# A change to a kernel

A Trainium2 kernel in raw Bass. Each change is traced through the code before it is run; then its result is given, and at the end why.

## The inputs

From the reference program:

~~~python
kernel_name = 'mk_seq_postln_d1_jaxref_r8_d7ed37'
~~~

The reference program's inputs, by name, type and shape:

~~~text
L0_attn_x: float32 [4, 1024, 128]
L0_attn_W_in: float32 [128, 416]
L0_attn_conv_k: float32 [4, 1, 160]
L0_attn_theta: float32 [1, 1, 32, 4, 8]
L0_attn_decay_slopes: float32 [28]
L0_attn_anchor_slopes: float32 [4]
L0_attn_score_scale: float32 [32]
L0_attn_W_re: float32 [4, 4]
L0_attn_W_im: float32 [4, 4]
L0_attn_norm_scale: float32 [8]
L0_attn_W_out: float32 [128, 128]
L0_ffn_router_w: float32 [8, 128]
L0_ffn_w_fc: float32 [8, 512, 128]
L0_ffn_w_proj: float32 [8, 128, 512]
L0_ffn_shared_fc: float32 [512, 128]
L0_ffn_shared_proj: float32 [128, 512]
~~~

## The kernel

This version passes the check below. Parts that the changes do not touch are left out, as marked.

~~~python
from collections import namedtuple
from contextlib import ExitStack
import concourse.bass as bass
from concourse import mybir
ALU = mybir.AluOpType
ACT = mybir.ActivationFunctionType
AX = mybir.AxisListType
F32 = mybir.dt.float32
F32R = mybir.dt.float32r
I32 = mybir.dt.int32
U32 = mybir.dt.uint32
P = 128
D = 128
B, L = 4, 1024
TPB = L // P
NT = B * TPB
# ... lines 17 to 23 left out
E, FF = 8, 512
FC = FF // P
NE = E + 1
GT = 4
# ... lines 28 to 31 left out
NG = NT // GT
NTOK = B * L
SG = NG // 2
# ... lines 35 to 57 left out
def build(nc, x, x_T, w_mem, w_query, consts, dist, tabs, W_out, router_T, w_up, w_down, out):
    with ExitStack() as c:
# ... lines 60 to 69 left out
        w2 = sb("w2", [P, NE, FC, D])
# ... lines 71 to 87 left out
        def _(sp):
            mem.sync(sp)
            mem.background(sp, dis.sync)
            rou.sync(sp)
            fin.sync(sp)
# ... lines 93 to 179 left out
def memory(nc, outer, once, x_T, w_mem, w_query, consts_d, dist_d, tabs, W_out, router_T, x,
           x_tok, y_all, ident, tri, rows, w_out, routerT, table):
    with ExitStack() as c:
# ... lines 183 to 186 left out
        def sem(name):
            return outer.enter_context(nc.semaphore("memory_" + name))
# ... lines 189 to 199 left out
        sp = sb("sp", [P, 8])
# ... lines 201 to 270 left out
        PART = CHUNKS[0][1]
        PARTS = L // PART
        z_at = [nsum[:, n * 512:n * 512 + HALO + PART] for n in range(PARTS)]
# ... lines 274 to 295 left out
        def background(s, weights):
            s.wait_ge(blanked, 1)
            expert, filled = 0, 0
            for i in range(GT, NT):
# ... lines 300 to 304 left out
                elif expert < NE:
# ... lines 306 to 312 left out
        def scalar(act, tail):
# ... lines 314 to 355 left out
            nc.scalar.activation(sp[:, 1:2], sp[:, 0:1], ACT.Exp).then_inc(soft_exp, 1)
# ... lines 357 to 396 left out
        def gpsimd(pool, tail):
# ... lines 398 to 408 left out
            ex, zt, z2, acc = sp[:, 1:2], sp[:, 3:4], sp[:, 4:5], sp[:, 5:6]
# ... lines 410 to 412 left out
            link(nc.gpsimd.tensor_scalar(acc, z2, 1.0 / 17, 1.0 / 15, ALU.mult, ALU.add))
            for k in (13, 11, 9, 7, 5, 3, 1):
                link(nc.gpsimd.tensor_scalar(acc, acc, z2, 1.0 / k, ALU.mult, ALU.add))
            link(nc.gpsimd.tensor_scalar(acc, acc, zt, 2.0, ALU.mult, ALU.mult))
            nc.gpsimd.tensor_scalar(sp[:, 7:8], acc, sp[:, 6:7], -1.0, ALU.add, ALU.mult).then_inc(soft_done, 1)
# ... lines 418 to 428 left out
            nc.gpsimd.tensor_tensor(wq[:], wq[:], wq_t[:], ALU.add).then_inc(wq_made, 1)
# ... lines 430 to 437 left out
            def carry(i):
# ... lines 439 to 442 left out
                pool.dma_start(feat[0:1, i % U].rearrange("p h c -> p (h c)"), last_rows[32 * b + 31:32 * b + 32, :],
                               accum_op=ALU.add).then_inc(carried[b], 16)
# ... lines 445 to 458 left out
        def tensor(pe, tail):
# ... lines 460 to 500 left out
            def queries(n):
# ... lines 502 to 505 left out
                elif n in (3, 6):
# ... lines 507 to 513 left out
            def phases(i):
# ... lines 515 to 517 left out
                elif i == 1 or b == 0:
# ... lines 519 to 521 left out
                for g in range(GK):
                    v = slice(g * KG, (g + 1) * KG)
# ... lines 524 to 550 left out
            for n in range(1, PARTS):
# ... lines 552 to 560 left out
            for i in range(NT):
# ... lines 562 to 568 left out
                if i == 0:
                    pe.wait_ge(z_read, PARTS)
# ... lines 571 to 581 left out
                elif i in (4, 10):
                    turn_den(i // 10)
                tail(i)
        def vector(dve, tail):
# ... lines 586 to 602 left out
            link(nc.vector.tensor_scalar(sp[:, 2:3], slope, -1.0, None, ALU.mult))
            nc.vector.tensor_tensor(sp[:, 0:1], slope, sp[:, 2:3], ALU.min).then_inc(soft_in, 1)
# ... lines 605 to 609 left out
            link(nc.vector.tensor_scalar(sp[:, 3:4], sp[:, 1:2], 2.0, None, ALU.add))
            nc.vector.tensor_scalar(sp[:, 6:7], slope, 0.0, None, ALU.max)
            nc.vector.reciprocal(sp[:, 4:5], sp[:, 3:4]).then_inc(soft_inv, 1)
            def filtered(n):
# ... lines 614 to 616 left out
                for t in range(1, TAPS):
                    ins = nc.vector.scalar_tensor_tensor(v, z_at[n][:, t:t + PART], taps[:, t:t + 1], v, ALU.mult, ALU.add)
# ... lines 619 to 621 left out
            def decayed(n):
# ... lines 623 to 629 left out
                nc.vector.scalar_tensor_tensor(lp[:, a:e], dist[:, a:e], sp[:, 7:8], lp[:, a:e], ALU.mult, ALU.add
                                               ).then_inc(lp_ready, 1)
            def denominators(h):
                cols = slice(h * HL, (h + 1) * HL)
# ... lines 634 to 636 left out
                nc.vector.tensor_tensor_scan(den[:, cols], one_row[:], pT[:, cols],
                                             den[:, HL - 1:HL] if h else 0.0, ALU.mult, ALU.add).then_inc(den_done, 1)
# ... lines 639 to 649 left out
            def fraction(i):
                dve.wait_ge(rnd_done, i + 1)
                v = feat[:, i % U, 0]
                nc.vector.scalar_tensor_tensor(v, v, -ROUND, ph[:], ALU.add, ALU.subtract).then_inc(frac_done, 1)
# ... lines 654 to 668 left out
            def reduce(i):
# ... lines 670 to 673 left out
                nc.vector.tensor_reduce(y_raw[:, j % 2, b, :], products(i)[:, 0:2].rearrange("p h (c m) -> p c h m", m=M),
                                        AX.XY, ALU.add).then_inc(red_done, 1)
# ... lines 676 to 692 left out
            for i in range(NT):
# ... lines 694 to 708 left out
                elif i == NT - B + 1:
# ... lines 710 to 721 left out
def dispatch(nc, outer, early, mem, x_tok, y_all, ident, tri, rows, w_out, routerT, w_up, w_down, w1, w2,
# ... lines 723 to 726 left out
    with ExitStack() as c:
# ... lines 728 to 731 left out
        def sem(name):
            return outer.enter_context(nc.semaphore("dispatch_" + name))
# ... lines 734 to 744 left out
        shid = sb("shid", [P, 2, FC, GT * P])
# ... lines 746 to 776 left out
        up_done = sem("up_done")
        rel_done = sem("rel_done")
        hid_done = sem("hid_done")
# ... lines 780 to 785 left out
        def group(g):
            return slice(g * GT, (g + 1) * GT)
        def sync(sp, e):
            arrived = shared_in if e == E else experts_in
            sp.dma_start(w1[:, e], w_up[:, e]).then_inc(arrived, 16)
            sp.dma_start(w2[:, e], w_down[:, e]).then_inc(arrived, 16)
        def tensor(pe):
# ... lines 793 to 842 left out
            def total():
                pe.wait_ge(seen_done, NG + 1)
                pe.wait_ge(slot_done, NG)
                nc.tensor.matmul(pr[:, GT * E:], ones_r[:], seen[:, NG % 2], start=True, stop=True).then_inc(total_done, 1)
            def up(g, q):
                n = g * FC + q
# ... lines 849 to 853 left out
                nc.tensor.matmul(sph[q % 2][:], w1[:, E, q * P:(q + 1) * P],
                                 x1T[:, g % XR].rearrange("p t c -> p (t c)"), start=True, stop=True
                                 ).then_inc(up_done, 1)
            def down(g, t):
                if t == 0:
                    pe.wait_ge(hid_done, g * FC + FC)
                    if g >= 2:
                        pe.wait_ge(added, g - 1)
                for q in range(FC):
                    last = nc.tensor.matmul(spo[g % 2][:, t * D:(t + 1) * D], shid[:, g % 2, q, t * P:(t + 1) * P],
                                            w2[:, E, q, :], start=(q == 0), stop=(q == FC - 1))
                if t == GT - 1:
                    last.then_inc(down_done, 1)
            def tail(i):
# ... lines 868 to 870 left out
                elif i == NT - 3:
                    turn_y(1)
                elif i == NT - 2:
# ... lines 874 to 876 left out
                elif i == NT - 1:
                    pe.wait_ge(ones_set, 1)
                    rank(0)
            def rest():
# ... lines 881 to 903 left out
                for g in range(2, NG):
                    if g + 2 < NG:
                        project(g + 2)
                    up(g, 0)
                    if g + 1 < NG:
                        turn_x(g + 1)
                    up(g, 1)
                    if g + 1 < NG:
# ... lines 912 to 914 left out
                    if g + 1 < NG:
# ... lines 916 to 921 left out
                    if g + 3 < NG:
                        turn_y(g + 3)
                    down(g - 1, 3)
                for t in range(GT):
                    down(NG - 1, t)
            return tail, rest
        def scalar(act):
# ... lines 929 to 943 left out
            def keep_x(g):
                act.wait_ge(xT_done, g + 1)
                if g >= XR:
                    act.wait_ge(up_done, (g - XR + 1) * FC)
                nc.scalar.copy(x1T[:, g % XR].rearrange("p t c -> p (t c)"), px[:]).then_inc(xT_kept, 1)
            def slope(g):
                act.wait_ge(gap_done, g + 1)
                nc.scalar.activation(ratio[:], gap[:], ACT.Tanh, scale=0.5).then_inc(ratio_done, 1)
            def weigh(g):
                act.wait_ge(ratio_done, g + 1)
                nc.scalar.activation(xrow[:, 0, group(g), D + 1], ratio[:], ACT.Copy, scale=0.5, bias=0.5)
                nc.scalar.activation(xrow[:, 1, group(g), D + 1], ratio[:], ACT.Copy, scale=-0.5, bias=0.5
                                     ).then_inc(weight_done, 1)
            def relu(g, q):
                n = g * FC + q
                act.wait_ge(up_done, n + 1)
                if n >= 2:
                    act.wait_ge(hid_done, n - 1)
                nc.scalar.activation(srel[:, q % 2, :], sph[q % 2][:], ACT.Relu).then_inc(rel_done, 1)
            def square(g, q):
                act.wait_ge(rel_done, g * FC + q + 1)
                if g >= 2:
                    act.wait_ge(down_done, g - 1)
                nc.scalar.activation(shid[:, g % 2, q, :], srel[:, q % 2, :], ACT.Square).then_inc(hid_done, 1)
            def tail(i):
                if i in (12, 20):
                    silu(i // 8 - 1)
                if i == NT - 4:
                    keep_y(0)
                if i == NT - 3:
                    for g in range(2, NG - 2):
                        silu(g)
                    nc.scalar.copy(tri_r[:], tri[:])
                    nc.scalar.activation(ones_r[:], tri[:], ACT.Copy, bias=1.0, scale=0.0).then_inc(ones_set, 1)
                    keep_y(1)
            def rest():
                keep_x(0)
                second_row(0)
                slope(0)
                weigh(0)
                keep_y(2)
                for g in range(NG):
                    if g == 1:
                        keep_x(2)
                    relu(g, 0)
                    if 1 < g < NG - 1:
                        keep_x(g + 1)
                    square(g, 0)
                    if 0 < g < NG - 1:
                        second_row(g + 1)
                    relu(g, 1)
                    if g == 0:
                        keep_x(1)
                    square(g, 1)
                    if g == 0:
                        second_row(1)
                    if 1 < g < NG - 1:
                        slope(g + 1)
                        weigh(g + 1)
                    relu(g, 2)
                    square(g, 2)
                    if g < 2:
                        slope(g + 1)
                        weigh(g + 1)
                    elif g == 4:
                        silu(7)
                    relu(g, 3)
                    square(g, 3)
                    if g == 2:
                        silu(6)
                    if g + 3 < NG:
                        keep_y(g + 3)
            return tail, rest
        def gpsimd(pool):
            def inverse_root(g):
                pool.wait_ge(var_done, g + 1)
                nc.gpsimd.tensor_tensor(root[:], var[:], minus_half[:], ALU.pow).then_inc(root_done, 1)
            def scatter(g):
                pool.wait_ge(row_done, g + 1)
                pool.wait_ge(weight_done, g + 1)
                pool.wait_ge(slot_done, g + 1)
                if g == 0:
                    pool.wait_ge(mem.table_set, 16 * mem.fills)
                for t in range(GT):
                    if t == 2 and g + 2 in POWERS:
# ... lines 1029 to 1035 stand in the diff
                        ).then_inc(sent[r], 16)
            def tail(i):
                if i >= NT - 2:
                    inverse_root(i - (NT - 2))
            def rest():
                for g in range(NG):
                    scatter(g)
            return tail, rest
        def vector(dve):
            cnt = [0]
            def link(ins):
                cnt[0] += 1
                ins.then_inc(chain, 1)
                dve.wait_ge(chain, cnt[0])
            def constants():
                dve.wait_ge(mem.later_in, 48)
                nc.vector.memset(minus_half[:], -0.5)
                nc.vector.tensor_scalar(seen[:].rearrange("p s e -> p (s e)"), rows[:, 0:2 * E], 0.0, None, ALU.mult
                                        ).then_inc(seen_done, 1)
                nc.vector.tensor_scalar(off[:], iota8, float(REGION), -1.0, ALU.mult, ALU.add)
                nc.vector.tensor_scalar(steps[:, 0], rows[:, 0:MOST], float(ROWS), float(ROWS), ALU.mult, ALU.add)
                nc.vector.tensor_scalar(steps[:, 1], rows[:, 0:MOST], float(P), None, ALU.mult)
                nc.vector.memset(one8[:], 1.0)
                link(nc.vector.memset(used[:], 0.0))
            def tokens():
                for r in range(2):
                    last = nc.vector.tensor_scalar(xrow[:, r, :, D:D + 1].bitcast(U32), token.unsqueeze(2),
                                                   float(r * NTOK), None, ALU.add)
                link(last)
            def residual(g):
                dve.wait_ge(proj_done, g + 1)
                if g:
                    dve.wait_ge(x1_done, g)
                else:
                    dve.wait_ge(mem.x_tok_in, 16 * B)
                link(nc.vector.tensor_tensor(res[:].rearrange("p t c -> p (t c)"), pb[:],
                                             x_tok[:, group(g), :].rearrange("p t c -> p (t c)"), ALU.add))
                for t in range(GT):
                    last = nc.vector.bn_stats(stats[:, t, :], res[:, t, :])
                link(last)
                for t in range(GT):
                    last = nc.vector.bn_aggr(mv[:, t, :], stats[:, t, :])
                link(last)
                nc.vector.tensor_scalar(var[:], mv[:, :, 1], EPS, None, ALU.add).then_inc(var_done, 1)
            def normalise(g):
                dve.wait_ge(var_done, g + 1)
                if g in POWERS:
                    dve.wait_ge(root_done, POWERS.index(g) + 1)
                else:
                    link(nc.vector.tensor_scalar(bits[:], var[:].bitcast(I32), 1, None, ALU.logical_shift_right))
                    link(nc.vector.tensor_scalar(root[:].bitcast(I32), bits[:], -1.0, float(ROOT_SEED), ALU.mult, ALU.add))
                for n in range(1 if g in POWERS else STEPS):
                    link(nc.vector.tensor_tensor(newton[:, 0], var[:], root[:], ALU.mult))
                    link(nc.vector.scalar_tensor_tensor(newton[:, 1], newton[:, 0], -0.5, root[:], ALU.mult, ALU.mult))
                    link(nc.vector.scalar_tensor_tensor(root[:], newton[:, 1], 1.5, root[:], ALU.add, ALU.mult))
                for t in range(GT):
                    last = nc.vector.tensor_scalar(xrow[:, 0, g * GT + t, 0:D], res[:, t, :], mv[:, t, 0:1],
                                                   root[:, t:t + 1], ALU.subtract, ALU.mult)
                last.then_inc(x1_done, 1)
            def choose(g):
                dve.wait_ge(log_done, g + 1)
                nc.vector.tensor_copy(lg[:].rearrange("p t e -> p (t e)"), pl).then_inc(log_kept, 1)
                dve.wait_ge(log_kept, g + 1)
                for t in range(GT):
                    last = nc.vector.max(best[:, t, :], lg[:, t, :])
                link(last)
                nc.vector.tensor_tensor(gap[:], best[:, :, 0], best[:, :, 1], ALU.subtract).then_inc(gap_done, 1)
                for t in range(GT):
                    last = nc.vector.max_index(which[:, t, :], best[:, t, :], lg[:, t, :])
                link(last)
                hv = hot[:, g % 2]
                link(nc.vector.tensor_tensor(hv, iota8.unsqueeze(1).unsqueeze(1).broadcast_to([P, 2, GT, E]),
                                             which[:, :, 0:2].rearrange("p t r -> p r t").unsqueeze(3)
                                             .broadcast_to([P, 2, GT, E]), ALU.is_equal))
                nc.vector.tensor_tensor(sel[:, g % 2], hv[:, 0], hv[:, 1], ALU.add).then_inc(sel_done, 1)
            def count(g):
                dve.wait_ge(sel_done, g + 1)
                link(nc.vector.tensor_reduce(part[:], sel[:, g % 2].bitcast(F32).rearrange("p t e -> p e t"), AX.X,
                                             ALU.add))
                nc.vector.tensor_tensor(seen[:, (g + 1) % 2], seen[:, g % 2].bitcast(F32), part[:], ALU.add
                                        ).then_inc(seen_done, 1)
            def place(g):
                dve.wait_ge(rank_done, g + 1)
                link(nc.vector.tensor_tensor(base[:], pr[:, 0:GT * E].rearrange("p (t e) -> p t e", e=E),
                                             off[:].unsqueeze(1).broadcast_to([P, GT, E]), ALU.add))
                link(nc.vector.tensor_tensor(hit[:], base[:].unsqueeze(1).broadcast_to([P, 2, GT, E]), hot[:, g % 2],
                                             ALU.mult))
                link(nc.vector.tensor_reduce(spot[:], hit[:], AX.X, ALU.add))
                nc.vector.tensor_copy(slot[:, :, group(g)], spot[:]).then_inc(slot_done, 1)
            def add_shared(g):
                dve.wait_ge(down_done, g + 1)
                nc.vector.tensor_tensor(y_all[:, group(g), :], spo[g % 2][:].rearrange("p (t c) -> p t c", c=D),
                                        xrow[:, 0, group(g), 0:D], ALU.add).then_inc(added, 1)
            def table_of_tiles():
# ... lines 1130 to 1133 left out
                link(nc.vector.tensor_reduce(whole[:, 0], fills[:], AX.X, ALU.add))
                link(nc.vector.tensor_tensor_scan(whole[:, 1], one8[:], whole[:, 0], 0.0, ALU.mult, ALU.add))
                link(nc.vector.tensor_scalar(stride[:], whole[:, 0], float(-ROWS), float(REGION), ALU.mult, ALU.add))
                link(nc.vector.tensor_tensor(past[:], rows[:, 0:FULL].unsqueeze(2).broadcast_to([P, FULL, E]),
                                             whole[:, 1].unsqueeze(1).broadcast_to([P, FULL, E]), ALU.is_ge))
                link(nc.vector.tensor_reduce(owner[:], past[:], AX.X, ALU.add))
                link(nc.vector.tensor_tensor(past[:], past[:], stride[:].unsqueeze(1).broadcast_to([P, FULL, E]),
                                             ALU.mult))
                link(nc.vector.tensor_reduce(moved[:], past[:], AX.X, ALU.add))
                nc.vector.tensor_scalar(expert[:, 0:FULL], owner[0:1, :], float(E - 1), None, ALU.min)
                nc.vector.scalar_tensor_tensor(start[:, 0:FULL], rows[0:1, 0:FULL], float(ROWS), moved[0:1, :], ALU.mult,
                                               ALU.add).then_inc(tabled, 1)
            def table_of_halves():
# ... lines 1147 to 1151 left out
                link(nc.vector.scalar_tensor_tensor(left[:], used[:, 0, 0:E], float(-ROWS), n_e, ALU.mult, ALU.add))
                link(nc.vector.tensor_tensor(fills[:], left[:].unsqueeze(2).broadcast_to([P, E, MOST]),
                                             steps[:, 1].unsqueeze(1).broadcast_to([P, E, MOST]), ALU.is_gt))
                link(nc.vector.tensor_reduce(halves[:, 0], fills[:], AX.X, ALU.add))
                link(nc.vector.tensor_tensor_scan(halves[:, 1], one8[:], halves[:, 0], 0.0, ALU.mult, ALU.add))
                link(nc.vector.tensor_tensor(stride[:], used[:, 0, 1:E + 1], used[:, 0, 0:E], ALU.subtract))
                link(nc.vector.tensor_scalar(stride[:], stride[:], float(ROWS), float(REGION), ALU.mult, ALU.add))
                link(nc.vector.scalar_tensor_tensor(stride[:], halves[:, 0], float(-P), stride[:], ALU.mult, ALU.add))
# ... lines 1160 to 1165 left out
                link(nc.vector.tensor_reduce(owner[:, 0:n], pv, AX.X, ALU.add))
                link(nc.vector.tensor_tensor(pv, pv, stride[:].unsqueeze(1).broadcast_to([P, n, E]), ALU.mult))
                link(nc.vector.tensor_reduce(moved[:, 0:n], pv, AX.X, ALU.add))
                link(nc.vector.tensor_scalar(moved[:, 0:n], moved[:, 0:n], base0[:], None, ALU.add))
                nc.vector.tensor_scalar(expert[:, FULL:], owner[0:1, 0:n], float(E - 1), None, ALU.min)
                nc.vector.scalar_tensor_tensor(start[:, FULL:], rows[0:1, 0:n], float(P), moved[0:1, 0:n], ALU.mult,
                                               ALU.add).then_inc(tabled, 1)
            def tail(i):
                if i == 0:
                    constants()
                elif i == NT - 4:
                    tokens()
                    residual(0)
                elif i == NT - 3:
                    normalise(0)
                elif i == NT - 2:
                    residual(1)
                    choose(0)
            def rest(reduce, invert, scale_last):
                place(0)
                count(0)
                normalise(1)
                residual(2)
                choose(1)
                normalise(2)
# ... lines 1191 to 1193 left out
                for g in range(1, NG - 1):
                    choose(g + 1)
                    if g + 2 < NG:
# ... lines 1197 to 1199 left out
                    if g + 2 < NG:
                        normalise(g + 2)
# ... lines 1202 to 1208 left out
                add_shared(NG - 2)
                table_of_halves()
                add_shared(NG - 1)
# ... lines 1212 to 1214 left out
def routed(nc, outer, dis, ident, w1, w2, expert, start, table, pick_dram):
# ... lines 1216 to 1218 left out
    with ExitStack() as c:
# ... lines 1220 to 1223 left out
        def sem(name):
            return outer.enter_context(nc.semaphore("routed_" + name))
# ... lines 1226 to 1228 left out
        w2c = sb("w2c", [P, U, FC, D])
        rel = sb("rel", [P, 2, 2 * ROWS])
        hid = sb("hid", [P, 2, FC * ROWS])
        ob = sb("ob", [P, U, HALVES, D])
        ph = [ps(f"ph{i}", [P, FC * ROWS]) for i in range(2)]
        ps("unused", [P, FC * P])
        po = ps("po", [P, FC * P])
        px = ps("px", [P, FC * P])
# ... lines 1237 to 1241 left out
        up_done = sem("up_done")
        rel_done = sem("rel_done")
        hid_done = sem("hid_done")
# ... lines 1245 to 1260 left out
        def sync(sp):
            sp.wait_ge(dis.tabled, 1)
            def load(t, u):
                if t == FULL:
                    sp.wait_ge(dis.tabled, 2)
                first = sp.value_load(start[0:1, t:t + 1], min_val=0, max_val=TABLE - ROWS)
                if t == 0:
                    for r in range(2):
                        sp.wait_ge(dis.sent[r], 16 * NT)
                if not early(t, XU):
                    sp.wait_ge(scattered[u], passes(t - XU))
                n = height(t)
                sp.dma_start(xg[:, t % XU, 0:n], table[bass.ds(first, n * P), :].rearrange("(h p) c -> p h c", p=P)
# ... lines 1274 to 1284 left out
        def tensor(pe):
# ... lines 1286 to 1292 left out
            def up(t, u):
# ... lines 1294 to 1297 left out
                per = FC // height(t)
                for q in range(FC):
# ... lines 1300 to 1303 left out
                    if q % per == per - 1:
                        last.then_inc(up_done, 1)
            def down(t, u):
                s = u % 2
                pe.wait_ge(hid_done, parts(t + 1))
# ... lines 1309 to 1311 left out
                for h in range(height(t)):
                    for q in range(FC):
                        last = nc.tensor.matmul(po[:, h * D:(h + 1) * D],
                                                hid[:, s, q * n + h * P:q * n + (h + 1) * P],
                                                w2c[:, u, q, :], start=(q == 0), stop=(q == FC - 1))
# ... lines 1317 to 1319 left out
                turn(1, 1)
                up(0, 0)
            def body(t, u):
                if not beyond(t, 1):
                    up(t + 1, (u + 1) % U)
                if not beyond(t, 2):
                    turn(t + 2, (u + 2) % U)
                down(t, u)
            tiles(front, body)
        def scalar(act):
            def keep_x(t, u):
                act.wait_ge(turned, t + 1)
                if not early(t, 2):
                    act.wait_ge(up_done, parts(t - 1))
                n = height(t) * P
                nc.scalar.copy(xs[:, u % 2, 0:n], px[:, 0:n]).then_inc(x_kept, 1)
            def rectified(t, u):
                s = u % 2
                for n in range(parts(t), parts(t + 1)):
                    o = (n - parts(t)) * FC * P
                    act.wait_ge(up_done, n + 1)
                    if n >= 2:
                        act.wait_ge(hid_done, n - 1)
                    nc.scalar.activation(rel[:, n % 2, :], ph[s][:, o:o + FC * P], ACT.Relu).then_inc(rel_done, 1)
            def squared(t, u):
                s = u % 2
                for n in range(parts(t), parts(t + 1)):
                    o = (n - parts(t)) * FC * P
                    act.wait_ge(rel_done, n + 1)
                    if o == 0 and not early(t, 2):
                        act.wait_ge(down_done, t - 1)
                    nc.scalar.activation(hid[:, s, o:o + FC * P], rel[:, n % 2, :], ACT.Square).then_inc(hid_done, 1)
            def front():
                keep_x(0, 0)
                keep_x(1, 1)
                rectified(0, 0)
                squared(0, 0)
            def body(t, u):
                if not beyond(t, 1):
                    rectified(t + 1, (u + 1) % U)
                if not beyond(t, 2):
                    keep_x(t + 2, (u + 2) % U)
                if not beyond(t, 1):
                    squared(t + 1, (u + 1) % U)
            tiles(front, body)
        def vector(dve):
            dve.wait_ge(dis.tabled, 1)
            dve.wait_ge(dis.experts_in, 32 * E)
            def weights(t, u):
                if t == FULL:
                    dve.wait_ge(dis.tabled, 2)
                e = dve.value_load(expert[0:1, t:t + 1], min_val=0, max_val=E - 1)
                if not early(t, U):
                    dve.wait_ge(down_done, t - U + 1)
                nc.vector.tensor_copy(w1c[:, u], w1[:, bass.ds(e, 1), :].rearrange("p o f -> p (o f)"))
                nc.vector.tensor_copy(w2c[:, u], w2[:, bass.ds(e, 1)].rearrange("p o c d -> p (o c) d")
                                      ).then_inc(w_ready, 1)
            def front():
                for t in range(3):
                    weights(t, t)
            def body(t, u):
                if not beyond(t, 3):
                    weights(t + 3, (u + 3) % U)
                dve.wait_ge(down_done, t + 1)
                if not early(t, U):
                    dve.wait_ge(scattered[u], passes(t - U))
                for h in range(height(t)):
                    last = nc.vector.tensor_scalar(ob[:, u, h, :], po[:, h * D:(h + 1) * D], xg[:, t % XU, h, D + 1:D + 2],
                                                   None, ALU.mult)
                last.then_inc(kept, 1)
            tiles(front, body)
        return RoutedStage(sync=sync, scalar=scalar, gpsimd=gpsimd, tensor=tensor, vector=vector,
                           scattered=[(scattered[t % U], passes(t)) for t in range(TILES - U, TILES)],
                           x_kept=x_kept, rel_done=rel_done, banks=parts(TILES), kept=kept)
def finish(nc, outer, rou, ident, y_all, eps, warm, pick_dram, out):
    with ExitStack() as c:
        def sb(name, shape, dt=F32):
            return c.enter_context(nc.sbuf_tensor("finish_" + name, shape, dt))
        def sem(name):
            return outer.enter_context(nc.semaphore("finish_" + name))
# ... lines 1400 to 1406 stand in the diff
        std = sb("std", [P, NG, GT])
        rstd = sb("rstd", [P, NG, GT])
        shift = sb("shift", [P, NG, GT])
        xo = sb("xo", [P, NG, GT, D])
# ... lines 1411 to 1417 stand in the diff
        rstd_done = sem("rstd_done")
        shift_done = sem("shift_done")
        act_done = sem("act_done")
        dve_done = sem("dve_done")
        eps_set = sem("eps_set")
        stored = sem("stored")
        def bank(n):
            return both[n % NG]
        def sync(sp):
            for scattered, count in rou.scattered:
                sp.wait_ge(scattered, count)
            def load(g):
                for r in range(2):
                    sp.dma_start(pick[:, r, g * GT:(g + 1) * GT, :],
                                 pick_dram[r * NTOK:(r + 1) * NTOK, :].rearrange("(p t) d -> p t d", p=P)
                                 [:, g * GT:(g + 1) * GT, :]).then_inc(picked[g][r], 16)
            def store(n):
                g, ts = PARTS[n]
                if n in BY_DVE:
                    sp.wait_ge(dve_done, BY_DVE.index(n) + 1)
                else:
                    sp.wait_ge(act_done, n + 1 - sum(d < n for d in BY_DVE))
                sp.dma_start(out[ts.start:ts.stop, g * P:(g + 1) * P, :].rearrange("b p d -> p b d"),
                             xo[:, g, ts.start:ts.stop]).then_inc(stored, 16)
            for g in range(NG):
                load(g)
            for n in range(len(PARTS)):
                store(n)
            sp.wait_ge(stored, 16 * len(PARTS))
        def tensor(pe):
            def shared(n):
                g, ts = PARTS[n]
                nc.tensor.matmul(bank(n)[:, ts.start * D:ts.stop * D], ident[:],
                                 y_all[:, g * GT + ts.start:g * GT + ts.stop, :].rearrange("p t d -> p (t d)"),
# ... lines 1452 to 1466 stand in the diff
            pe.wait_ge(rou.x_kept, TILES)
            shared(6)
            pe.wait_ge(rou.rel_done, rou.banks)
            for g in range(4):
                shared(g)
            pe.wait_ge(rou.kept, TILES)
            shared(5)
            for n in range(len(PARTS)):
                if n == 5:
                    pe.wait_ge(act_done, 1)
                    shared(NG)
                picks(n)
        def scalar(act):
            def root(n):
                g, ts = PARTS[n]
                act.wait_ge(var_done, n + 1)
                nc.scalar.activation(std[:, g, ts.start:ts.stop], mv[:, g, ts.start:ts.stop, 1], ACT.Sqrt, bias=eps[:]
                                     ).then_inc(std_done, 1)
            def normalise(n, ts):
                g = PARTS[n][0]
                act.wait_ge(shift_done, n + 1)
                for t in ts:
                    last = nc.scalar.activation(xo[:, g, t, :], bank(n)[:, t * D:(t + 1) * D], ACT.Identity,
                                                bias=shift[:, g, t:t + 1], scale=rstd[:, g, t:t + 1])
                if ts[-1] == PARTS[n][1][-1]:
                    last.then_inc(act_done, 1)
            act.wait_ge(eps_set, 1)
            nc.scalar.activation(warm[:], eps[:], ACT.Sqrt)
            for n in range(AS_THEY_COME):
                root(n)
                normalise(n, (0, 1, 2, 3))
            root(AS_THEY_COME)
            for n in range(AS_THEY_COME, NG - 1):
                normalise(n, (0, 1))
                root(n + 1)
                normalise(n, (2, 3))
# ... lines 1503 to 1513 stand in the diff
                g, ts = PARTS[n]
                dve.wait_ge(both_done, n + 1)
                for t in ts:
                    last = nc.vector.bn_stats(stats[:, g, t, :], bank(n)[:, t * D:(t + 1) * D])
                last.then_inc(stats_done, 1)
                dve.wait_ge(stats_done, n + 1)
                for t in ts:
                    last = nc.vector.bn_aggr(mv[:, g, t, :], stats[:, g, t, :])
                last.then_inc(var_done, 1)
            def invert(n):
                g, ts = PARTS[n]
                v = slice(ts.start, ts.stop)
                dve.wait_ge(std_done, n + 1)
                dve.wait_ge(var_done, n + 1)
                nc.vector.reciprocal(rstd[:, g, v], std[:, g, v]).then_inc(rstd_done, 1)
# ... lines 1529 to 1536 stand in the diff
                last.then_inc(dve_done, 1)
            for n in range(AS_THEY_COME + 1):
                measure(n)
                invert(n)
            measure(AS_THEY_COME + 1)
            for n in range(AS_THEY_COME + 1, len(PARTS)):
                if n + 1 < len(PARTS):
# ... lines 1544 to 1550 stand in the diff
    import concourse.bacc as bacc
    from concourse import mybir as mb
    from concourse.bass_utils import run_bass_kernel_spmd as run
    nc = bacc.Bacc("TRN2", target_bir_lowering=False, num_devices=1)
    def flat(name):
        return np.asarray(inputs["L0_attn_" + name], np.float32)
    def ffn(name):
        return np.asarray(inputs["L0_ffn_" + name], np.float32)
    x, W_in, conv = flat("x"), flat("W_in"), flat("conv_k")[:, 0]
    consts = np.zeros((P, NCONST), np.float32)
    consts[:, 0] = np.tile(np.concatenate([flat("decay_slopes"), flat("anchor_slopes")]), B)
    consts[:, 1] = np.tile(flat("score_scale"), B)
    consts[:, 2:6] = np.tile(conv[:, KH:KH + K].T, (B, 1))
    consts[:, 6:14] = flat("norm_scale")
    consts[:, 14:18] = np.diagonal(flat("W_re"))
    consts[:, 18:22] = np.diagonal(flat("W_im"))
    consts[:, 22:38] = np.tile(flat("theta").reshape(GK, KG, M).transpose(1, 0, 2).reshape(KG, GK * M), (2, 1))
    consts[:, 38:102] = np.tile(np.eye(KG), (2, 1))
    consts[:, 102:] = conv[:, 0:KH].reshape(TAPS * KH)
    pos = np.arange(L)
    tabs = np.zeros((P, 2 * P + P + NT), np.float32)
    tabs[:, 0:P] = np.eye(P)
    tabs[:, P:2 * P] = np.triu(np.ones((P, P)))
    tabs[:, 2 * P:3 * P] = np.arange(P)
    tabs[:, 3 * P:] = NT * np.arange(P)[:, None] + np.arange(NT)
    up = np.concatenate([ffn("w_fc"), ffn("shared_fc")[None]])
    down = np.concatenate([ffn("w_proj"), ffn("shared_proj")[None]])
    arrays = {
        "x": x,
        "x_T": x.transpose(2, 0, 1),
        "w_mem": W_in[:, 0:KH + K],
        "w_query": W_in[:, KH + K:].reshape(D, KQ * HM, 2).transpose(0, 2, 1),
        "consts": consts,
        "dist": np.stack([(L - 1 - pos) if k % K < K - 4 else pos for k in range(P)]),
        "tabs": tabs,
        "W_out": flat("W_out"),
        "router_T": ffn("router_w").T,
        "w_up": up.transpose(2, 0, 1),
        "w_down": down.reshape(NE, D, FC, P).transpose(3, 0, 2, 1),
    }
    arrays = {n: np.ascontiguousarray(a, np.float32) for n, a in arrays.items()}
    args = [nc.dram_tensor(n, a.shape, mb.dt.float32, kind="ExternalInput").ap() for n, a in arrays.items()]
    out = nc.dram_tensor("out", (B, L, D), mb.dt.float32, kind="ExternalOutput").ap()
    build(nc, *args, out)
    r = run(nc, [arrays], core_ids=[0])
    return r.results[0]["out"]
~~~

## The check

Each version is built for the chip and then run in the instruction-level simulator with its race detector on. The run must end, and the outputs must be finite and agree with the reference within bounds. A version can fail by a data race, a semaphore race, a deadlock, NaN or inf, wrong values, a read of memory that it has not written, or a refusal by the build. The simulator fills memory that was never written with NaN and refuses most reads of bytes that still belong to an earlier tile.

## Change 1, to the kernel above

~~~diff
--- before.py
+++ after.py
@@ -1029,7 +1029,8 @@
                         inverse_root(g + 2)
                     n = g * GT + t
                     for r in range(2):
-                        pool.wait_ge(hid_done if r else up_done, g * FC + t + 1)
+                        if n:
+                            pool.wait_ge(hid_done if r else up_done, g * FC + t + 1)
                         nc.gpsimd.indirect_dma_start(
                             out=table, in_=xrow[:, r, n, :], in_offset=None,
                             out_offset=bass.IndirectOffsetOnAxis(ap=slot[:, r, n:n + 1], axis=0)
@@ -1400,7 +1401,6 @@
         AS_THEY_COME = 1
         PARTS = [(g, range(GT)) for g in range(NG - 1)] + [(NG - 1, range(0, 2)), (NG - 1, range(2, GT))]
         BY_DVE = (NG,)
-        BY_POOL = (3, 4, 5, 6)
         pick = sb("pick", [P, 2, NT, D])
         stats = sb("stats", [P, NG, GT, 6])
         mv = sb("mv", [P, NG, GT, 2])
@@ -1411,7 +1411,6 @@
         both = [c.enter_context(nc.psum_tensor(f"finish_both{g}", [P, GT * D], F32)) for g in range(NG)]
         picked = [[sem(f"picked{g}_{r}") for r in range(2)] for g in range(NG)]
         both_done = sem("both_done")
-        pooled = sem("pooled")
         stats_done = sem("stats_done")
         var_done = sem("var_done")
         std_done = sem("std_done")
@@ -1452,15 +1451,11 @@
                                  start=True, stop=False)
             def picks(n):
                 g, ts = PARTS[n]
-                if g in BY_POOL:
-                    pe.wait_ge(pooled, BY_POOL.index(g) + 1)
-                last_r = 0 if g in BY_POOL else 1
-                for r in range(last_r + 1):
-                    if g not in BY_POOL:
-                        pe.wait_ge(picked[g][r], 16)
+                for r in range(2):
+                    pe.wait_ge(picked[g][r], 16)
                     last = nc.tensor.matmul(bank(n)[:, ts.start * D:ts.stop * D], ident[:],
                                             pick[:, r, g * GT + ts.start:g * GT + ts.stop, :].rearrange("p t d -> p (t d)"),
-                                            start=False, stop=(r == last_r))
+                                            start=False, stop=(r == 1))
                 last.then_inc(both_done, 1)
             shared(4)
             shared(7)
@@ -1503,11 +1498,7 @@
             root(NG)
             normalise(NG - 1, (0, 1))
         def gpsimd(pool):
-            for n, g in enumerate(BY_POOL):
-                for r in range(2):
-                    pool.wait_ge(picked[g][r], 16)
-                v = slice(g * GT, (g + 1) * GT)
-                nc.gpsimd.tensor_tensor(pick[:, 0, v, :], pick[:, 0, v, :], pick[:, 1, v, :], ALU.add).then_inc(pooled, 1)
+            return
         def vector(dve):
             nc.vector.memset(eps[:], EPS).then_inc(eps_set, 1)
             def measure(n):
@@ -1529,8 +1520,8 @@
                 dve.wait_ge(rstd_done, n + 1)
                 nc.vector.scalar_tensor_tensor(shift[:, g, v], mv[:, g, v, 0], -1.0, rstd[:, g, v], ALU.mult, ALU.mult
                                                ).then_inc(shift_done, 1)
-            def normalise(n):
-                g, ts = PARTS[n]
+            def normalise(n, ts):
+                g = PARTS[n][0]
                 for t in ts:
                     last = nc.vector.tensor_scalar(xo[:, g, t, :], bank(n)[:, t * D:(t + 1) * D], mv[:, g, t, 0:1],
                                                    rstd[:, g, t:t + 1], ALU.subtract, ALU.mult)
@@ -1544,7 +1535,7 @@
                     measure(n + 1)
                 invert(n)
                 if n in BY_DVE:
-                    normalise(n)
+                    normalise(n, PARTS[n][1])
         return FinishStage(sync=sync, scalar=scalar, gpsimd=gpsimd, tensor=tensor, vector=vector)
 def kernel(**inputs):
     import numpy as np
~~~

### Trace

1. The diff, in order.
- Hunk 1: in `scatter(g)`, the `pool.wait_ge(hid_done if r else up_done, ...)` becomes conditional on `n`. It touches the POOL queue, the reads of `xrow[:, r, 0, :]` and `slot[:, r, 0:1]`, and the writes to `table`.
- Hunk 2: the `BY_POOL` tuple goes.
- Hunk 3: the semaphore `pooled` goes.
- Hunk 4: `picks(n)` waits on `picked[g][0]` and `picked[g][1]` and issues two matmuls for every group. It touches `pick`, the `both` banks and `both_done`.
- Hunk 5: the POOL additions into `pick[:, 0, v, :]` go, and `gpsimd` returns.
- Hunks 6 and 7: the Vector `normalise` takes `ts` as an argument, with one call site.

2. Constants. P=128 and L=1024 give TPB=8 and NT=32. GT=4 gives NG=8, and FC=4. So `n = g*4 + t` runs from 0 to 31 and is zero only at g=0, t=0. The two waits that vanish are `up_done >= 1` (r=0) and `hid_done >= 1` (r=1). At n=1 the waits are `>= 2` as before, at n=16 `>= 17`, at n=31 `>= 32`. Both counters reach NG*FC = 32.

3. Did `up_done >= 1` carry the only order for the data of tile 0? Each part of the row is taken in turn.
- Columns 0:D of `xrow[:, 0, 0]` come from `normalise(0)` on Vector, which ends in `last.then_inc(x1_done, 1)`.
- Columns 0:D of row set 1 come from `second_row(0)`, whose body is left out; `row_done >= 1` is still waited for.
- Column D+1 comes from `weigh(0)`, whose last ACTIVATE increments `weight_done`. ScalarE is a strict FIFO queue, and the r=0 write is in front of the incrementing one.
- Column D comes from `tokens()`, which ends in `link(last)`, so Vector itself waits for it.

4. The path for the first item needs checking without `up_done`. In the ScalarE `rest()`, `keep_x(0)` begins with `act.wait_ge(xT_done, g + 1)`. Its producer is `turn_x(0)` on PE, which transposes the normalised rows; its lines are not printed. After it come `second_row(0)`, `slope(0)` and `weigh(0)`. Any use by ScalarE of those rows is behind that wait, and POOL then waits for both `row_done` and `weight_done`. The old `up_done >= 1` rested on the same transpose through `x1T`, so it added no writer of `xrow`. `pool.wait_ge(row_done, g + 1)` and its neighbour hold the order.

5. Index operand and destination. `slot[:, :, group(0)]` is written by `tensor_copy` in `place(0)` with `.then_inc(slot_done, 1)`, and POOL waits `slot_done >= 1`. The initial fills of `table` are DMAs, and `pool.wait_ge(mem.table_set, 16 * mem.fills)` stands before the t loop at g=0, outside the new condition. The DMA page asks for the full completion count before a dependent DMA is issued, and that is what this wait takes.

6. Could the first scatter now overlap a later write of its source? After tile 0 is weighted, the printed writers of `xrow` address other groups: `normalise(1)` writes tiles 4 to 7, `weigh(1)` likewise. `add_shared` only reads. `slot` columns are per group too. Nothing overwrites tile 0 during a longer or earlier flight.

7. Semaphore effects of hunk 1. `sent[r]` still gets 32 increments of 16, and the reader waits for `16 * NT`. A wait has been taken out, so no new cycle can form there. `inverse_root(2)` at t=2, if 2 is in `POWERS`, still comes after the n=1 waits and has its own `var_done >= 3`.

8. Hunks 2, 3 and 5: names. `BY_POOL` and `pooled` are locals of `finish`, whose body is fully printed between listing and diff. Their uses were in `picks` and `gpsimd`, all changed; no name is left dangling. `gpsimd(pool)` with a bare `return` is valid, and `FinishStage(... gpsimd=gpsimd ...)` still has its field. The build loses one semaphore and no SBUF tensor, so addresses in SBUF do not move.

9. Hunk 4, who fills `pick`? `load(g)` issues one DMA per r, each `.then_inc(picked[g][r], 16)`, on a semaphore of its own. Each therefore has one increment source and cannot be met by a different transfer. PE waits for 16 on both. For g=3, formerly the POOL sum was read from set 0; now sets 0 and 1 are both raw. With the POOL addition gone no row is counted twice: y + pick0 + pick1.

10. PSUM group by hand. n=0: `shared(0)` writes all 512 columns of `both[0]` with start=True, stop=False; `picks(0)` adds r=0 with stop=False and r=1 with stop=True. n=3 and n=6 now do the same. n=7 uses bank 7, columns 0:256; both matmuls name the same columns as `shared(7)`. Operands are SBUF F32, the output is at most 512 fp32, and the identity is the one used already.

11. n=8 is the odd one: `bank(8)` is `both[0]`, columns 256:512. PE reaches it at n=5 with `pe.wait_ge(act_done, 1)` and `shared(8)`, start=True, which clears the bits of all of bank 0. Is group 0 finished by then? `act_done` 1 comes from the ScalarE `normalise(0, (0,1,2,3))`, which waits `shift_done >= 1`, which follows Vector's `bn_stats` of bank 0. Both readers are done, and no other group is open there. `picks(8)` then accumulates onto columns whose bits are set.

12. Does the two-matmul form on banks 3 to 6 collide with a reader? Vector reads bank n in `measure(n)` after `dve.wait_ge(both_done, n + 1)`. The increment sits on the r=1 matmul, `last`, and matmuls complete in program order, so both writes have landed. ScalarE comes later through `shift_done`.

13. Is there a cycle in the finish? SP issues all loads before any store, so `picked` needs only `rou.scattered`. PE needs `act_done >= 1` at n=5, which rests on `both_done >= 1` and Vector's n=0 work. Vector `invert(n)` needs `std_done >= n+1`; ScalarE calls `root` in order 0, 1, 2 to 7, 8, where `root(n+1)` needs `var_done >= n+2`, given by `measure(n+1)` before `invert(n)`. The chain moves on every trip.

14. POOL removal: did the block order `pick` reuse? The only other writer is the load DMA, issued once per (g, r) after the `rou.scattered` waits. Those are unchanged. The final store counts are unchanged too.

15. Hunks 6 and 7. The call is `normalise(8, PARTS[8][1])`, so g=7 and ts=range(2, 4), the same tiles, bank 0 and columns as before. `dve_done` still increments once, and SP waits for 1 at n=8. ScalarE covers tiles 0 and 1 of g=7 through `normalise(7, (0, 1))`.

16. Weighing. No fault was found. The riskiest new access is the first indirect DMA's read of `xrow[:, r, 0, :]`, now without its up and hid waits; the row, weight and slot waits plus `mem.table_set` close it. Next is PE's direct read of `pick[:, 1]` for g 3 to 6, closed by `pe.wait_ge(picked[g][r], 16)`. The remaining doubt is in the unprinted `second_row` and `turn_x`. The forecast is a pass.

Verdict before the run: it passes the check (chance of passing: 95 in 100).

### Result

The version passed the check. It also gave the right result on a Trainium2 chip.

## Why change 1 passed

A near version failed with a data race:

~~~text
PsumBankConflict: PSUM bank conflict (core 0): Activation READ(finish_both6) and the earlier DVE READ(finish_both6) both use PSUM bank 6, partitions 0-31, and nothing orders them: the earlier instruction is DVE instruction #809 and engine Activation is only synchronized with DVE instructions through #807.
[cut]
~~~

From that version to this one:

~~~diff
--- before.py
+++ after.py
@@ -1402,5 +1402,4 @@
         PARTS = [(g, range(GT)) for g in range(NG - 1)] + [(NG - 1, range(0, 2)), (NG - 1, range(2, GT))]
         BY_DVE = (NG,)
-        BOTH_WAYS = NG - 2
         pick = sb("pick", [P, 2, NT, D])
         stats = sb("stats", [P, NG, GT, 6])
@@ -1435,8 +1434,6 @@
                 g, ts = PARTS[n]
                 if n in BY_DVE:
-                    sp.wait_ge(dve_done, 2)
+                    sp.wait_ge(dve_done, BY_DVE.index(n) + 1)
                 else:
-                    if n == BOTH_WAYS:
-                        sp.wait_ge(dve_done, 1)
                     sp.wait_ge(act_done, n + 1 - sum(d < n for d in BY_DVE))
                 sp.dma_start(out[ts.start:ts.stop, g * P:(g + 1) * P, :].rearrange("b p d -> p b d"),
@@ -1487,5 +1484,5 @@
                     last = nc.scalar.activation(xo[:, g, t, :], bank(n)[:, t * D:(t + 1) * D], ACT.Identity,
                                                 bias=shift[:, g, t:t + 1], scale=rstd[:, g, t:t + 1])
-                if ts[-1] == PARTS[n][1][-1] or n == BOTH_WAYS:
+                if ts[-1] == PARTS[n][1][-1]:
                     last.then_inc(act_done, 1)
             act.wait_ge(eps_set, 1)
@@ -1498,6 +1495,5 @@
                 normalise(n, (0, 1))
                 root(n + 1)
-                if n != BOTH_WAYS:
-                    normalise(n, (2, 3))
+                normalise(n, (2, 3))
             root(NG)
             normalise(NG - 1, (0, 1))
@@ -1539,7 +1535,5 @@
                     measure(n + 1)
                 invert(n)
-                if n == BOTH_WAYS:
-                    normalise(n, (2, 3))
-                elif n in BY_DVE:
+                if n in BY_DVE:
                     normalise(n, PARTS[n][1])
         return FinishStage(sync=sync, scalar=scalar, gpsimd=gpsimd, tensor=tensor, vector=vector)
~~~

The easiest place to break is a `both` bank read by ScalarE and Vector in the final normalisation. The deciding rule is on the PSUM page and in the message: two engines may not use one bank and quadrant unordered, even if both only read.

Here Vector reads bank 6 only in `measure(6)`. Its `bn_stats` are followed by `dve.wait_ge(stats_done, n + 1)`, then `invert(6)` raises `shift_done` to 7. ScalarE's `normalise(6, ...)` starts after `act.wait_ge(shift_done, n + 1)`, so Vector's reads are over.

The near version set `BOTH_WAYS = NG - 2`, which is 6. After `invert(6)` had released ScalarE, Vector ran `normalise(n, (2, 3))` on `finish_both6` while ScalarE read tiles 0 and 1 there. The message names that pair of reads. #807 is likely the `shift` instruction and #809 the second `tensor_scalar`.

This version leaves Vector only part 8. `bank(8)` is `both[0]`, and `pe.wait_ge(act_done, 1)` before `shared(NG)` puts ScalarE's reads of bank 0 ahead of its reuse. ScalarE then works on bank 7.

The dropped waits at `n` = 0 leave `row_done`, `weight_done`, `slot_done` and `mem.table_set` ahead of the first scatter. The direct reads of `pick` wait for 16 on each `picked[g][r]`. The chip run was also right.

The trace in hindsight. The forecast was right. Steps 11 and 12 decided the bank question: `act_done` guards the reuse of bank 0, and `shift_done` puts ScalarE after Vector's statistics.

Step 13 is false in "given by `measure(n+1)` before `invert(n)`". For n = 0 and n = 1, `measure(1)` and `measure(2)` follow `invert(0)` and `invert(1)`. No cycle arises, since those inverts need only `root(0)` and `root(1)`.

Steps 3 and 4 rested on the left-out bodies of `second_row` and `turn_x`. The pass settles that doubt for the simulator, and the chip gave the right result in its run.

To carry over. When a normalisation of PSUM tiles is moved or split between ScalarE and Vector, list each engine's reads per bank, and check at each handover of a bank that the other engine's next read waits for a semaphore raised by the first engine's last read before it or by a later compute instruction of that engine, disjoint columns included.
